# A change to a kernel

A Trainium2 kernel in Tile. Each change is traced through the code before it is run; then its result is given, and at the end why.

## The inputs

From the reference program:

~~~python
kernel_name = 'mk_seq_postln_d1_jaxref_r4_00c25b'
~~~

The reference program's inputs, by name, type and shape:

~~~text
L0_attn_hidden_states: float32 [8, 1024, 256]
L0_attn_Wq: float32 [256, 256]
L0_attn_bq: float32 [256]
L0_attn_Wk: float32 [256, 256]
L0_attn_bk: float32 [256]
L0_attn_Wv: float32 [256, 256]
L0_attn_bv: float32 [256]
L0_attn_Wo: float32 [256, 256]
L0_attn_bo: float32 [256]
L0_attn_gru_const: float32 [1, 16, 1, 1]
L0_attn_gru_W: float32 [8, 16]
L0_attn_gru_b: float32 [8]
L0_attn_rel_embed: float32 [80, 16]
L0_ffn_Wr: float32 [8, 256]
L0_ffn_W1: float32 [8, 256, 1024]
L0_ffn_b1: float32 [8, 1024]
L0_ffn_W2: float32 [8, 1024, 256]
L0_ffn_b2: float32 [8, 256]
L0_ffn_fw1: float32 [256, 1024]
L0_ffn_fb1: float32 [1024]
L0_ffn_fw2: float32 [1024, 256]
L0_ffn_fb2: float32 [256]
~~~

## The kernel

This version passes the check below. Parts that the changes do not touch are left out, as marked.

~~~python
import math
from contextlib import ExitStack
import numpy as np
import concourse.bass as bass
import concourse.tile as tile
from concourse import mybir
from concourse.masks import make_identity
from concourse._compat import with_exitstack
F32 = mybir.dt.float32
BF16 = mybir.dt.bfloat16
I32 = mybir.dt.int32
F32R = mybir.dt.float32r
AF = mybir.ActivationFunctionType
ALU = mybir.AluOpType
AX = mybir.AxisListType
PSUM = bass.MemoryType.PSUM
DRAM = bass.MemoryType.DRAM
P = 128
H, D = 16, 16
NG, HG = 4, 4
E = H * D
NE, TOP_K = 8, 2
FF = 1024
NBUCKET, MAX_DIST = 80, 200
CH = 512
REACH = 192
NEAR = 2
EDGE = (NEAR + 1) * P - 1
STRIP = 2 * EDGE + 2
WIN = P + 2 * REACH
HALF = P // 2
MWIN = (2 * NEAR + 1) * P - HALF
FAR_ROW, SHIFT_ROW = D, D + 8
PRODUCTS = ((0, 0), (0, 1), (0, 2), (1, 0), (1, 1), (2, 0))
R_FAR, R_SHIFT, R_ALL = 6 * D, 6 * D + 24, 6 * D + 26
HP = 2
LEAD = 21
SHIFT_AT = -LEAD % 16
DIVIDE_AT = 10
EPS = 1e-5
META = 5
M_TOK, M_PL, M_W = E, E + 1, E + 3
FAR_AWAY = 1 << 20
FULL, GRAN = 3, 256
def bucket_of(rel):
    rel = np.asarray(rel, np.int32)
    nb = NBUCKET // 2
    exact = nb // 2
    dist = np.abs(rel)
    large = np.log(np.maximum(dist, 1).astype(np.float32) / np.float32(exact))
    large = large / np.float32(math.log(MAX_DIST / exact)) * np.float32(nb - exact)
    large = np.minimum((np.float32(exact) + large).astype(np.int32), nb - 1)
    return (rel > 0) * nb + np.where(dist < exact, dist, large)
def capacity(tokens):
    return max(int(1.25 * (tokens * TOP_K / NE)), 4)
def fallback_rows(tokens):
    return max(-(-(tokens - capacity(tokens)) // P) * P, P)
@with_exitstack
def tile_attention_moe(
# ... lines 60 to 63 left out
    wk: bass.AP,
    wv: bass.AP,
    wo: bass.AP,
    bq: bass.AP,
# ... lines 68 to 73 left out
    rel: bass.AP,
    wr: bass.AP,
    w1: bass.AP,
    b1: bass.AP,
# ... lines 78 to 83 left out
):
    nc = tc.nc
    B, N, _ = x.shape
    T = B * N
    NI = N // P
    NCH = N // CH
    IPC = CH // P
    NK = E // P
    NF = FF // P
    CAP = capacity(T)
    assert CAP % P == 0 and N % CH == 0
    FB0 = NE * CAP
    ROWS = FB0 + fallback_rows(T)
    NT = T // P
    keep = ctx.enter_context(tc.tile_pool(name="keep", bufs=1))
    dram = ctx.enter_context(tc.tile_pool(name="dram", bufs=1, space=DRAM))
    xd = dram.tile([ROWS, E + META], F32, name="xd")
    yd = dram.tile([FB0 + 1, E], F32, name="yd")
    ident = keep.tile([P, P], F32, name="ident")
    make_identity(nc, ident)
    slot_i = [keep.tile([P, NT], I32, name=f"slot_i{k}") for k in range(TOP_K)]
    counts = keep.tile([P, NE + 1], I32, name="counts")
    neghalf = keep.tile([P, NI], F32, name="neghalf")
    nc.vector.memset(neghalf, -0.5)
    def layernorm(ypool, ys, outs, tag):
        n = len(ys)
        mv = ypool.tile([P, n, 2], F32, tag=f"mv{tag}", name="mv")
        for t, y in enumerate(ys):
            st = ypool.tile([P, 6], F32, tag=f"st{tag}", name="st")
            nc.vector.bn_stats(st, y)
            nc.vector.bn_aggr(mv[:, t, :], st)
        rstd = ypool.tile([P, n], F32, tag=f"rstd{tag}", name="rstd")
        nc.vector.tensor_scalar(rstd, mv[:, :, 1], EPS, None, ALU.add)
        rs = ypool.tile([P, n], F32, tag=f"rs{tag}", name="rs")
        nc.gpsimd.tensor_tensor(rs, rstd, neghalf[:, :n], ALU.pow)
        for t, (y, o) in enumerate(zip(ys, outs)):
            nc.vector.tensor_scalar(
                o, y, mv[:, t, 0:1], rs[:, t : t + 1], ALU.subtract, ALU.mult
            )
    with ExitStack() as at:
        cst = at.enter_context(tc.tile_pool(name="cst", bufs=1))
        perb = at.enter_context(tc.tile_pool(name="perb", bufs=2))
        once = at.enter_context(tc.tile_pool(name="once", bufs=1))
        work = at.enter_context(tc.tile_pool(name="work", bufs=2))
        rt = at.enter_context(tc.tile_pool(name="rt", bufs=1))
        ps_s = at.enter_context(tc.tile_pool(name="ps_s", bufs=2, space=PSUM))
        ps_m = at.enter_context(tc.tile_pool(name="ps_m", bufs=1, space=PSUM))
        ps_x = at.enter_context(tc.tile_pool(name="ps_x", bufs=1, space=PSUM))
        ps_o = at.enter_context(tc.tile_pool(name="ps_o", bufs=1, space=PSUM))
        UB = H // HP
        STEPS = NI * NCH
        UNITS = B * UB
        banks = [(ps_x, "bank")]
        def bank(name):
            pool, tag = banks[0]
            banks.append(banks.pop(0))
            return pool.tile([P, CH], F32, tag=tag, name=name)
        def load_x(b):
            xt = perb.tile([P, NI, E + META], F32, tag="xt", name=f"xt{b}")
            nc.sync.dma_start(
                out=xt[:, :, :E], in_=x[b].rearrange("(t p) e -> p t e", p=P)
            )
            batches[b].xt = xt
        def load_piece(b, n, tag="xp", bufs=3):
            xp = work.tile([P, 2, E], F32, tag=tag, name=f"xp{b}_{n}", bufs=bufs)
            nc.sync.dma_start(
                out=xp,
                in_=x[b, n * 2 * P : (n + 1) * 2 * P, :].rearrange(
                    "(t p) e -> p t e", p=P
                ),
            )
            return xp
        first_pieces = [load_piece(0, n) for n in range(3)]
        first_pieces.append(load_piece(0, 3, "rest", 2))
        emb = work.tile([NBUCKET, H], F32, tag="osb", name="emb", bufs=1)
        nc.sync.dma_start(out=emb, in_=rel)
        gb_ld = cst.tile([P, 2, 4], F32, name="gb_ld")
        nc.sync.dma_start(
            out=gb_ld.rearrange("p g o -> p (g o)"), in_=gru_b.to_broadcast([P, 8])
        )
        gw_ld = cst.tile([P, 2, 4], F32, name="gw_ld")
        nc.sync.dma_start(out=gw_ld.rearrange("p g o -> p (g o)"), in_=gru_w)
        gc_sb = cst.tile([P, H], F32, name="gc_sb")
        nc.sync.dma_start(out=gc_sb, in_=gru_c.to_broadcast([P, H]))
        wq_sb = cst.tile([P, NK, E], F32, name="wq_sb")
        wk_sb = cst.tile([P, NK, E], F32, name="wk_sb")
        bq_sb = cst.tile([P, NK], F32, name="bq_sb")
        bk_sb = cst.tile([P, NK], F32, name="bk_sb")
        for sb, src in ((wk_sb, wk), (wq_sb, wq)):
            for k in range(NK):
                nc.scalar.dma_start(
                    out=sb[:, k, :].rearrange("p (h d) -> p h d", d=D),
                    in_=src[k * P : (k + 1) * P, :].rearrange("p (h w) -> p h w", w=32)[
                        :, :, :D
                    ],
                )
        heads_b = dram.tile([2, H, D], F32, name="heads_b")
        nc.scalar.dma_start(
            out=heads_b[0], in_=kcl[8, :].rearrange("(h w) -> h w", w=32)[:, :D]
        )
        for g in range(H // HG):
            nc.scalar.dma_start(
                out=heads_b[1, g * HG : (g + 1) * HG, :],
                in_=bq[:, g].rearrange("(r w) -> r w", w=32)[:HG, :D],
            )
        for sb, which in ((bk_sb, 0), (bq_sb, 1)):
            nc.scalar.dma_start(
                out=sb,
                in_=heads_b[which].rearrange("h d -> (h d)").rearrange("(k p) -> p k", p=P),
            )
        wv_sb = cst.tile([P, NK, E], F32, name="wv_sb")
        wr_sb = cst.tile([P, NK, NE], F32, name="wr_sb")
        wo_sb = cst.tile([P, NK, E], F32, name="wo_sb")
        bo_sb = cst.tile([P, E], F32, name="bo_sb")
        bv_sb = cst.tile([P, E], F32, name="bv_sb")
        def later_weights():
            for sb, src in ((wv_sb, wv), (wr_sb, wr)):
                nc.sync.dma_start(out=sb, in_=src.rearrange("(k p) m -> p k m", p=P))
            nc.sync.dma_start(out=bv_sb, in_=bv.to_broadcast([P, E]))
            nc.sync.dma_start(out=bo_sb, in_=wo[D : D + 1, :].to_broadcast([P, E]))
            for h in range(H):
                k, r = divmod(h * D, P)
                nc.sync.dma_start(
                    out=wo_sb[r : r + D, k, :], in_=wo[h * 32 : h * 32 + D, :]
                )
        scale = 1.0 / math.sqrt(D)
        nc.vector.tensor_scalar(wq_sb, wq_sb, scale, None, ALU.mult)
        nc.vector.tensor_scalar(bq_sb, bq_sb, scale, None, ALU.mult)
        gs = cst.tile([P, 2], F32, name="gs")
        nc.vector.tensor_reduce(gs, gw_ld, AX.X, ALU.add)
        gb = cst.tile([P, 2], F32, name="gb")
        nc.vector.tensor_reduce(gb, gb_ld, AX.X, ALU.add)
        wg = cst.tile([P, NK, H, 2], F32, name="wg")
        nc.vector.tensor_copy(
            wg.rearrange("p k h g -> p (k h) g"),
            gs.unsqueeze(1).to_broadcast([P, NK * H, 2]),
        )
# ... lines 221 to 225 left out
        anti = cst.tile([P, P], F32, name="anti")
# ... lines 227 to 231 left out
        ones = cst.tile([P, P], F32, name="ones")
        nc.gpsimd.memset(ones, 1.0)
        later = cst.tile([P, P], F32, name="later")
# ... lines 235 to 239 left out
        sums = cst.tile([P, 4 * CH // 32], F32, name="sums")
        nc.vector.memset(sums[:32], 1.0)
        ones16 = cst.tile([P, P], BF16, name="ones16")
        nc.gpsimd.tensor_copy(ones16, ones)
        later16 = cst.tile([P, P], BF16, name="later16")
        nc.gpsimd.tensor_copy(later16, later)
        sel = cst.tile([12, 4, 32], BF16, name="sel")
# ... lines 247 to 252 left out
        rank = cst.tile([P, NE], F32, name="rank")
# ... lines 254 to 257 left out
        number = cst.tile([P, NI], F32, name="number")
# ... lines 259 to 262 left out
        stripd = dram.tile([H, STRIP], F32, name="stripd")
        stripb = dram.tile([2, H, STRIP], BF16, name="stripb")
        pe = bank("pe")
        nc.tensor.transpose(pe[:H, :NBUCKET], emb, ident[:NBUCKET, :NBUCKET])
        embT = cst.tile([H, NBUCKET], F32, name="embT")
        nc.vector.tensor_copy(embT, pe[:H, :NBUCKET])
        strip = work.tile([H, STRIP], F32, tag="bias", name="strip")
# ... lines 270 to 277 left out
        back = work.tile([H, STRIP], F32, tag="bias", name="back")
# ... lines 279 to 285 left out
        blocks = dram.tile([H, P, WIN], F32, name="blocks")
# ... lines 287 to 293 left out
        strip16 = work.tile([H, 2, STRIP], BF16, tag="biasb", name="strip16")
        nc.vector.memset(strip16, 0.0)
        nc.vector.tensor_copy(strip16[:, 0, : STRIP - HALF], strip[:, HALF:])
        nc.vector.tensor_tensor(
            strip16[:, 1, : STRIP - HALF], strip[:, : STRIP - HALF], strip[:, HALF:],
            ALU.subtract,
        )
        nc.sync.dma_start(out=stripb.rearrange("a h u -> h a u"), in_=strip16)
        far = bucket_of(np.arange(REACH + 1, N))
        farn = bucket_of(-np.arange(REACH + 1, N))
        assert len(set(far)) == 1 and len(set(farn)) == 1
        farb = cst.tile([P, 2, H], F32, name="farb")
        for side, bk in enumerate((int(farn[0]), int(far[0]))):
            nc.sync.dma_start(
                out=farb[:, side, :], in_=rel[bk : bk + 1, :].to_broadcast([P, H])
            )
        zero = cst.tile([P, 1, E + META], F32, name="zero")
        nc.gpsimd.memset(zero, 0.0)
        gd = [dram.tile([H, N], F32, name=f"gd{i}") for i in range(2)]
        qd = [dram.tile([3, E, N], BF16, name=f"qd{i}") for i in range(2)]
        kd = [dram.tile([3, E, N], BF16, name=f"kd{i}") for i in range(2)]
        dd = [dram.tile([3, E, N // 2], BF16, name=f"dd{i}") for i in range(2)]
        fd = [dram.tile([3, NI, H, N], BF16, name=f"fd{i}") for i in range(2)]
        eps_c = cst.tile([P, NI], F32, name="eps_c")
        nc.vector.memset(eps_c, EPS)
        zero16 = zero[:, 0, :E].bitcast(BF16)
        for t in fd:
            flat = t.rearrange("a j h n -> (a j h n)").rearrange(
# ... lines 322 to 326 left out
        QS = [cst.tile([R_ALL, HP, N], BF16, name=f"qs{i}") for i in range(3)]
        KS = [cst.tile([R_ALL, HP, N], BF16, name=f"ks{i}") for i in range(3)]
        KD = [cst.tile([R_SHIFT, HP, N // 2], BF16, name=f"ks_d{i}") for i in range(2)]
        pattern = once.tile([R_ALL, HP, N], F32, tag="oD", name="pattern")
# ... lines 331 to 334 left out
            for r in range(R_SHIFT, R_ALL):
                nc.sync.dma_start(out=pattern[r : r + 1, h, :], in_=kcr[8:9, :])
        assert B * NI <= 256
        incl = [cst.tile([P, NE + 1, NI], BF16, name=f"incl{i}") for i in range(2)]
        prefix = [cst.tile([P, 2 * NI], BF16, name=f"prefix{i}") for i in range(3)]
        for t in prefix:
            nc.vector.memset(t, 0.0)
        o_acc = ps_o.tile([P, CH], F32, name="o_acc")
        nc.vector.memset(o_acc, 0.0)
        later_weights()
        at.enter_context(tc.manual_schedule())
        def clearing():
            for rows in (xd[:, :], yd[1:, :]):
                per, width = rows.shape[0] // P, rows.shape[1]
                spread = rows.rearrange("(p n) e -> p n e", p=P)
                for lo in range(0, per, 4):
                    n = min(4, per - lo)
                    nc.sync.dma_start(
                        out=spread[:, lo : lo + n, :],
                        in_=zero[:, :, :width].to_broadcast([P, n, width]),
                    )
                    for _ in range(4):
                        yield
            nc.sync.dma_start(out=yd[0:1, :], in_=zero[0:1, 0, :E])
        def first_part(n, parts, rest):
            after(n, lambda: nc.scalar.copy(parts[:, 0, :], rest))
            after(n + 1, lambda: nc.gpsimd.tensor_tensor(
                rest, rest, parts[:, 0, :], ALU.subtract
            ))
        def second_part(n, parts, rest):
            after(n, lambda: nc.scalar.copy(parts[:, 1, :], rest))
            after(n + 1, lambda: nc.gpsimd.tensor_tensor(
                parts[:, 2, :], rest, parts[:, 1, :], ALU.subtract
            ))
        class Batch:
            pass
        def first_parts(parts, rest):
            nc.scalar.copy(parts[:, 0, :], rest)
            nc.gpsimd.tensor_tensor(rest, rest, parts[:, 0, :], ALU.subtract)
        def last_parts(parts, rest):
            nc.scalar.copy(parts[:, 1, :], rest)
            nc.gpsimd.tensor_tensor(parts[:, 2, :], rest, parts[:, 1, :], ALU.subtract)
        BANK, HELD, SLOW, FREE, ODD = range(5)
        waiting = []
        def after(n, what):
            waiting.append([n, what])
        def tick():
            for w in waiting:
                w[0] -= 1
            for w in [w for w in waiting if w[0] <= 0]:
                waiting.remove(w)
                w[1]()
        def prologue(b, pieces):
            me = batches[b]
            xT = once.tile([P, NK, N], F32, tag="xT", name=f"xT{b}")
            for n in range(NI // 2):
                yield BANK
                pt = bank("pt")
                ptv = pt.rearrange("p (k t n) -> p k t n", k=NK, t=2)
                for k in range(NK):
                    for t in range(2):
                        nc.tensor.transpose(
                            ptv[:, k, t, :], pieces[n][:, t, k * P : (k + 1) * P], ident
                        )
                yield HELD
                nc.scalar.copy(
                    xT[:, :, n * 2 * P : (n + 1) * 2 * P],
                    pt.rearrange("p (k n) -> p k n", k=NK),
                )
                if len(pieces) < NI // 2:
                    pieces.append(load_piece(b, len(pieces)))
            streams.start(gating(b, xT))
            yield from halves(b, xT, 0)
            v = perb.tile([P, NI, H, D + 1], F32, tag="v", name=f"v{b}")
            me.v = v
            nc.gpsimd.memset(v[:, :, :, D : D + 1], 1.0)
            for j in range(0, NI, 2):
                yield BANK
                pv = bank("pv")
                pvv = pv.rearrange("p (j e) -> p j e", j=2)
                for jj in range(2):
                    for k in range(NK):
                        nc.tensor.matmul(
                            pvv[:, jj, :],
                            xT[:, k, (j + jj) * P : (j + jj + 1) * P],
                            wv_sb[:, k, :],
                            start=(k == 0),
                            stop=(k == NK - 1),
                        )
                yield SLOW
                for jj in range(2):
                    nc.vector.tensor_tensor(
                        v[:, j + jj, :, 0:D],
                        pvv[:, jj, :].rearrange("p (h d) -> p h d", h=H),
                        bv_sb.rearrange("p (h d) -> p h d", h=H),
                        ALU.add,
                    )
            yield from halves(b, xT, 1)
        def gating(b, xT):
            me = batches[b]
            z = work.tile([P, NI, H, 2], F32, tag="z", name="z", bufs=1)
            for t in range(0, NI, 4):
                yield BANK
                pg = bank("pg")[:, : 8 * H].rearrange("p (t m) -> p t m", t=4)
                for tt in range(4):
                    for k in range(NK):
# ... lines 441 to 455 left out
            z = z.rearrange("p t h g -> p (t h) g")
            nc.scalar.activation(z, z, AF.Tanh, scale=0.5)
            yield FREE
            nc.gpsimd.tensor_scalar(z, z, 0.5, 0.5, ALU.mult, ALU.add)
            g3 = rt.tile([P, NI, 3, H], F32, tag="g", name="g")
# ... lines 461 to 474 left out
            yield BANK
            pr = bank("pr")
            nc.tensor.matmul(
                pr[:, : NI * H].rearrange("p (t h) -> p t h", t=NI), anti, g,
# ... lines 479 to 481 left out
            me.grev = rt.tile([P, NI, H], F32, tag="grev", name="grev", bufs=2)
            nc.scalar.copy(me.grev.rearrange("p t h -> p (t h)"), pr[:, : NI * H])
            for c in range(NCH):
                yield BANK
                pt = bank("pgt")[: 3 * H, :]
                for i in range(IPC):
                    nc.tensor.transpose(
# ... lines 489 to 493 left out
                gT = rt.tile([H, CH], F32, tag="gT", name="gT", bufs=2)
                nc.scalar.copy(gT, pt[:H, :])
                parts = work.tile([3 * H, 3, CH], BF16, tag="parts", name="parts", bufs=3)
                nc.scalar.copy(parts[:, 0, :], pt)
                yield SLOW
                rest = work.tile([3 * H, CH], F32, tag="rest", name="rest")
                nc.vector.tensor_tensor(rest, pt, parts[:, 0, :], ALU.subtract)
                def store(c=c, gT=gT, parts=parts):
                    nc.sync.dma_start(
# ... lines 503 to 520 left out
                second_part(1, parts, rest)
                after(3, store)
            def done():
                me.gated = True
            after(4, done)
        def halves(b, xT, m):
            me = batches[b]
            ms = slice(m * P, (m + 1) * P)
            for c in range(NCH):
                for w_sb, b_sb, dst in ((wk_sb, bk_sb, kd), (wq_sb, bq_sb, qd)):
                    yield BANK
                    cs = slice(c * CH, (c + 1) * CH)
                    bias = b_sb[:, m : m + 1]
                    pq = bank("pq")
                    for k in range(NK):
                        nc.tensor.matmul(
# ... lines 537 to 540 left out
                    parts = work.tile([P, 3, CH], BF16, tag="parts", name="parts", bufs=3)
                    nc.scalar.activation(
                        parts[:, 0, :], pq, AF.Identity, bias=bias, scale=1.0
                    )
                    pv = pq.rearrange("p (j a n) -> p j a n", a=2, n=HALF)
                    if dst is kd:
                        second = rt.tile([P, CH // 2], F32, tag="second", name="second")
                        sv = second.rearrange("p (j n) -> p j n", n=HALF)
                        nc.scalar.activation(
                            sv, pv[:, :, 1, :], AF.Identity, bias=bias, scale=1.0
                        )
                    yield SLOW
                    rest = work.tile([P, CH], F32, tag="rest", name="rest")
                    nc.vector.scalar_tensor_tensor(
                        rest, pq, bias, parts[:, 0, :], ALU.add, ALU.subtract
                    )
                    second_part(1, parts, rest)
                    after(3, lambda t=parts, dst=dst, cs=cs: nc.sync.dma_start(
                        out=dst[b % 2][:, ms, cs].rearrange("a r n -> r a n"), in_=t
                    ))
                    if dst is kd:
                        dif = rt.tile([P, CH // 2], F32, tag="dif", name="dif")
                        dparts = work.tile(
                            [P, 3, CH // 2], BF16, tag="dparts", name="dparts"
                        )
                        nc.vector.scalar_tensor_tensor(
                            dif.rearrange("p (j n) -> p j n", n=HALF),
                            pv[:, :, 0, :], bias, sv, ALU.add, ALU.subtract,
                        )
                        first_part(1, dparts, dif)
                        second_part(3, dparts, dif)
                        after(5, lambda t=dparts, c=c: nc.sync.dma_start(
                            out=dd[b % 2][
                                :, ms, c * (CH // 2) : (c + 1) * (CH // 2)
# ... lines 575 to 577 left out
            def done():
                me.rows = (m + 1) * P
            after(6, done)
        def add_bias(b, t):
            xt = batches[b].xt
            nc.gpsimd.tensor_tensor(
                xt[:, t : t + 2, :E], xt[:, t : t + 2, :E],
                bo_sb.unsqueeze(1).to_broadcast([P, 2, E]), ALU.add,
            )
        def epilogue(b, me):
# ... lines 588 to 605 left out
            mv = rt.tile([P, NI, 2], F32, tag="mva", name="mva")
            for t in range(NI):
                if t % 2 == 0:
                    yield FREE
                st = rt.tile([P, 6], F32, tag="sta", name="sta", bufs=2)
# ... lines 611 to 613 left out
            rs = rt.tile([P, NI], F32, tag="rsa", name="rsa")
            nc.gpsimd.tensor_tensor(rs, mv[:, :, 1], eps_c, ALU.add)
            nc.gpsimd.tensor_tensor(rs, rs, neghalf, ALU.pow)
            off = rt.tile([P, NI], F32, tag="offa", name="offa")
# ... lines 618 to 627 left out
            lg = rt.tile([P, NI, NE], F32, tag="lg", name="lg")
            for t in range(0, NI, 2):
# ... lines 630 to 638 left out
                x1T = rt.tile([P, 2, NK, P], F32, tag="x1T", name="x1T")
# ... lines 640 to 650 left out
            def small(tag, *shape):
                return rt.tile([P, *shape], F32, tag=tag, name=f"{tag}{b}")
            def over_e(a):
                return a.unsqueeze(2).to_broadcast([P, NI, NE])
# ... lines 655 to 707 left out
            def running(e):
                a, c = prefix[1][:, live], prefix[2][:, live]
                add(a, who, prefix[0][:, NI - 1 : 2 * NI - 1])
                add(c, a, prefix[1][:, NI - 2 : 2 * NI - 2])
                if b:
                    add(a, c, before[:, e, NI - 1 : NI].to_broadcast([P, NI]))
                    add(now[:, e, :], a, prefix[2][:, NI - 4 : 2 * NI - 4])
                else:
                    add(now[:, e, :], c, prefix[2][:, NI - 4 : 2 * NI - 4])
            def count(e):
                pc = bank("pc")[:, :NI]
                nc.tensor.matmul(pc, ones16, now[:, e, :], start=True, stop=False)
                nc.tensor.matmul(pc, later16, who, start=False, stop=True)
                return pc
# ... lines 722 to 777 left out
        def scatters(b, xt):
            for t in range(NI):
                col = b * NI + t
                for k in range(TOP_K):
                    yield ODD
                    nc.gpsimd.indirect_dma_start(
# ... lines 784 to 787 left out
                        in_=xt[:, t, :],
                        in_offset=None,
                    )
        batches = [Batch() for _ in range(B)]
        units = [Batch() for _ in range(UNITS)]
        def load_unit(u, which):
            b, hp = divmod(u, UB)
            assert batches[b].gated and batches[b].rows >= (hp + 1) * HP * D
            heads = slice(hp * HP * D, (hp + 1) * HP * D)
            if which == 2:
                nc.sync.dma_start(
                    out=QS[u % 3][R_FAR:R_SHIFT],
# ... lines 800 to 802 left out
                )
            src, dst = ((kd, KS[u % 3]), (dd, KD[u % 2]), (qd, QS[u % 3]))[which]
            for r, parts in enumerate(PRODUCTS):
                nc.sync.dma_start(
                    out=dst[r * D : (r + 1) * D],
                    in_=src[b % 2][parts[which != 2], heads, :].rearrange(
                        "(h d) n -> d h n", d=D
                    ),
                )
        def load_max_bias(u):
            hp = u % UB
            biasb = work.tile([P, HP * 2 * MWIN + HALF], BF16, tag="biasb", name=f"biasb{u}")
            view = biasb[:, : HP * 2 * MWIN].rearrange("p (h a u) -> p h a u", h=HP, a=2)
            sd = stripb[:, :, :]
            for a in range(2):
                nc.sync.dma_start(
                    out=view[:, :, a, :],
                    in_=bass.AP(
                        sd.tensor, sd.offset + (a * H + hp * HP) * STRIP,
                        [[1, P], [STRIP, HP], [1, MWIN]],
                    ),
                )
            units[u].biasb = biasb
        def clear_max_bias(u):
            view = units[u].biasb[:, : HP * 2 * MWIN].rearrange(
                "p (h a u) -> p h a u", h=HP, a=2
            )
            nc.gpsimd.memset(view[:HALF, :, :, :HALF], 0.0)
            nc.gpsimd.memset(view[HALF:, :, :, MWIN - HALF :], 0.0)
        def load_bias(u):
            hp = u % UB
            bias = work.tile([P, HP, WIN], F32, tag="bias", name=f"bias{u}")
            nc.sync.dma_start(
                out=bias,
                in_=blocks[hp * HP : (hp + 1) * HP, :, :].rearrange("h p u -> p h u"),
            )
            units[u].bias = bias
        SPLIT = 4
        def load_gates(u, which):
            b, hp = divmod(u, UB)
            lo, hi = (near(0)[0], near(SPLIT - 1)[1]) if which == 0 else (
                near(SPLIT)[0], near(NI - 1)[1]
            )
            gates = rt.tile([P, HP, hi - lo], F32, tag=f"gates{which}", name=f"gates{u}")
# ... lines 847 to 852 left out
            )
            if which == 0:
                units[u].gates, units[u].gb = {}, {}
            units[u].gates[which] = lo, gates
        def near(j):
            return max(j * P - REACH, 0), min((j + 1) * P + REACH, N)
        def gate_biases(u, j):
            me = units[u]
            lo, hi = near(j)
            off = lo - (j * P - REACH)
            at, gates = me.gates[int(j >= SPLIT)]
            gb_ = work.tile([P, HP, WIN], F32, tag="gb", name=f"gb{u}_{j}", bufs=4)
            nc.gpsimd.tensor_tensor(
                gb_[:, :, off : off + hi - lo],
                me.bias[:, :, off : off + hi - lo],
                gates[:, :, lo - at : hi - at],
                ALU.mult,
            )
            me.gb[j] = gb_
        def diagonal(u, i):
            b, hp = divmod(u, UB)
            dg = work.tile([P, HP, P], BF16, tag="dgb", name=f"dgb{u}_{i}", bufs=8)
            nc.gpsimd.tensor_tensor(
                dg,
                anti.unsqueeze(1).to_broadcast([P, HP, P]),
                batches[b].grev[:, i, hp * HP : (hp + 1) * HP]
                .unsqueeze(2)
                .to_broadcast([P, HP, P]),
                ALU.mult,
            )
            return dg
# ... lines 884 to 907 left out
        def max_first(m):
# ... lines 909 to 916 left out
            if n == 0:
                me.mh = rt.tile([P, HP, NI], F32, tag="mh", name=f"mh{u}", bufs=2)
            me.over = rt.tile([P, CH], F32, tag="over", name="over", bufs=2)
            pm = ps_m.tile([P, CH], F32, tag="pm1", name="pm1")
            half_scores(m, 1, pm)
            nc.scalar.activation(me.over, pm, AF.Relu)
        def max_second(m, common=False):
            pm = bank("pm") if common else ps_m.tile([P, CH], F32, tag="pm0", name="pm0")
            half_scores(m, 0, pm)
            units[m // STEPS].rest = pm
        def max_fold(m):
# ... lines 928 to 930 left out
            nc.vector.tensor_tensor_reduce(
                out=me.over,
                in0=me.rest,
                in1=me.over,
                scale=1.0,
                scalar=-3.0e38,
                op0=ALU.add,
# ... lines 938 to 940 left out
        def shift(u):
            me = units[u]
            pmr = bank("pmr")
            nc.tensor.transpose(
                pmr[: HP * NI, :P], me.mh.rearrange("p h i -> p (h i)"), ident
            )
            yield HELD
            rows = rt.tile([HP * NI, 2, P], BF16, tag="row", name=f"row{u}", bufs=2)
            nc.scalar.mul(rows[:, 0, :], pmr[: HP * NI, :P], -1.0)
            yield SLOW
            nc.vector.scalar_tensor_tensor(
                rows[:, 1, :], pmr[: HP * NI, :P], -1.0, rows[:, 0, :],
                ALU.mult, ALU.subtract,
            )
            def store():
                for a in range(2):
                    nc.sync.dma_start(
                        out=QS[u % 3][R_SHIFT + a : R_SHIFT + a + 1].rearrange(
                            "o h (i q) -> o (h i) q", q=P
                        ),
                        in_=rows[:, a, :],
                    )
            after(1, store)
        def scores(u, j, c):
            me = units[u]
            qs, ks = QS[u % 3], KS[u % 3]
            me.sc = ps_s.tile([P, HP, CH], F32, tag="sc", name=f"sc{u}_{j}")
            for h in range(HP):
                nc.tensor.matmul(
                    me.sc[:, h, :],
                    ks[:, h, j * P : (j + 1) * P],
                    qs[:, h, c * CH : (c + 1) * CH],
                    start=True,
                    stop=True,
                )
        def exps(u, j, c):
# ... lines 977 to 988 left out
            pr = work.tile([P, HP, CH], F32, tag="pr", name=f"pr{u}_{j}", bufs=5)
            nc.scalar.activation(pr, sc, AF.Exp)
            me.pr = (me.pr if c else []) + [pr]
        def products(u, j, prs):
            b, hp = divmod(u, UB)
            for c in range(NCH):
                for h in range(HP):
                    r = (c * HP + h) * 32
                    nc.tensor.matmul(
                        o_acc[r : r + D + 1, :],
                        batches[b].v[:, j, hp * HP + h, :],
                        prs[c][:, h, :],
                        start=(j == 0),
                        stop=(j == NI - 1),
                    )
        def take_outputs(u):
            me = units[u]
            me.osb = work.tile([P, CH], F32, tag="osb", name=f"osb{u}", bufs=1)
            nc.scalar.copy(me.osb, o_acc)
            def move_sums():
                for a in range(3):
                    nc.sync.dma_start(
                        out=sums[(a + 1) * 32 : (a + 2) * 32, :],
                        in_=me.osb[D::32, :].rearrange("r (p n) -> r p n", p=8),
                    )
            def first():
                nc.vector.reciprocal(sums, sums)
                me.rp = rt.tile([P, 4 * CH // 32], BF16, tag="rp", name=f"rp{u}")
                nc.vector.tensor_copy(me.rp, sums)
            def others():
                nc.vector.tensor_tensor(sums[64:], sums[64:], me.rp[64:], ALU.subtract)
                nc.vector.tensor_copy(me.rp[64:], sums[64:])
                nc.vector.tensor_tensor(me.rp[96:], sums[96:], me.rp[96:], ALU.subtract)
            def move_back():
                me.recs = rt.tile([12, CH], BF16, tag="recs", name=f"recs{u}")
                nc.sync.dma_start(
                    out=me.recs.rearrange("q (p n) -> q p n", p=8), in_=me.rp[32:]
                )
            after(1, move_sums)
            after(3, first)
            after(4, others)
            after(5, move_back)
        def divide(u):
            b, hp = divmod(u, UB)
            me = units[u]
            pb = bank("pb")
            nc.tensor.matmul(
                pb, sel.rearrange("p h m -> p (h m)"), me.recs, start=True, stop=True
            )
            yield SLOW
            nc.vector.tensor_tensor(me.osb, me.osb, pb, ALU.mult)
            def store():
                if hp == 0:
                    batches[b].oD = once.tile([P, NK, N], F32, tag="oD", name=f"oD{b}")
                oD = batches[b].oD
                k, r0 = divmod(hp * HP * D, P)
                for c in range(NCH):
                    for h in range(HP):
                        r = (c * HP + h) * 32
                        nc.sync.dma_start(
                            out=oD[r0 + h * D : r0 + (h + 1) * D, k, c * CH : (c + 1) * CH],
                            in_=me.osb[r : r + D, :],
                        )
            after(1, store)
        OVER = 5
        class Streams:
            def __init__(self):
                self.of = []
                self.own = []
                self.holder = None
                self.read = None
                self.moved = []
            def start(self, *gens):
                started = ([g, next(g, OVER)] for g in gens)
                self.of = self.of + [st for st in started if st[1] != OVER]
            def go(self, st):
                st[1] = next(st[0], OVER)
                self.moved.append(st)
                self.holder = st if st[1] in (HELD, SLOW) else None
            def held(self):
                self.moved = []
                self.read = None
                if self.holder:
                    self.read = self.holder[1]
                    self.go(self.holder)
            def free(self, odd=True):
                tick()
                for st in list(self.of):
                    if (st[1] == FREE or odd and st[1] == ODD) and st not in self.moved:
                        holder = self.holder
                        self.go(st)
                        self.holder = holder
                self.of = [st for st in self.of if st[1] != OVER]
            def bank(self, others=True):
                if self.holder:
                    return
                if self.own:
                    self.go([self.own.pop(0), BANK])
                    return
                for st in self.of:
                    if others and st[1] == BANK and st not in self.moved:
                        self.go(st)
                        self.of.sort(key=lambda x: x is st)
                        break
            def step(self):
                self.held()
                self.free()
                self.bank()
            def drain(self):
                while self.of or self.own or self.holder or waiting:
                    self.step()
        streams = Streams()
        for u in range(2):
            load_max_bias(u)
        load_bias(0)
        batches[0].rows, batches[0].gated = 0, False
        streams.start(prologue(0, first_pieces))
        while batches[0].rows < P or not batches[0].gated:
            streams.step()
        for t in KS:
            nc.gpsimd.tensor_copy(t[R_FAR:], pattern[R_FAR:])
        for t in KD:
            nc.gpsimd.memset(t[R_FAR:], 0.0)
        clear = clearing()
        for u in range(2):
            for which in range(3):
                load_unit(u, which)
            clear_max_bias(u)
        for which in range(2):
            load_gates(0, which)
        for m in range(LEAD):
            if m:
                max_fold(m - 1)
            if m == STEPS:
                streams.drain()
                streams.own.append(shift(0))
            streams.held()
            max_first(m)
            streams.free()
            streams.bank()
            max_second(m)
        streams.drain()
        for j in range(2):
            gate_biases(0, j)
        G = UNITS * STEPS
        def rows(b):
            yield FREE
            load_x(b)
            for _ in range(3):
                yield FREE
            for t in range(0, NI, 2):
                if t % 4 == 0:
                    yield FREE
                add_bias(b, t)
        def begin(b):
            if b + 1 < B:
                batches[b + 1].rows, batches[b + 1].gated = 0, False
                yield FREE
                pieces = [load_piece(b + 1, n) for n in range(3)]
                yield FREE
                yield FREE
                yield from prologue(b + 1, pieces)
        for g in range(G + 12):
            u, s = divmod(g, STEPS)
            j, c = divmod(s, NCH)
            b, sb = divmod(g, UB * STEPS)
            m = g + LEAD
            if g < G:
                if sb == 14:
                    assert not streams.of or streams.of[0][0].__name__ == "scatters"
                    if b:
                        streams.start(epilogue(b - 1, batches[b - 1]))
                    streams.start(begin(b))
                if sb == 60:
                    streams.start(rows(b))
                if u + 2 < UNITS:
                    for which, at_ in enumerate((3, 4, 6)):
                        if s == at_:
                            load_unit(u + 2, which)
                    if s == 1:
                        load_max_bias(u + 2)
                    if s == 7:
                        clear_max_bias(u + 2)
                if u + 1 < UNITS:
                    if s == 0:
                        load_bias(u + 1)
                    for which, at_ in enumerate((8, 15)):
                        if s == at_:
                            load_gates(u + 1, which)
                if m <= G:
                    max_fold(m - 1)
# ... lines 1180 to 1189 left out
            if c == 1 and g < G:
                prs = units[u].pr
            if u and s == DIVIDE_AT:
                streams.own.append(divide(u - 1))
            if s == SHIFT_AT and u + 1 < UNITS:
                streams.own.append(shift(u + 1))
            behind = c == 0 and streams.read == SLOW
            others = s + 1 != SHIFT_AT
            if not behind:
                streams.bank(others)
            if m < G and g < G:
                max_second(m, c == 0 and not behind and not streams.holder)
            if behind:
                streams.bank(others)
            if g < G and c == 0:
                gu, gj = divmod(g // 2 + 2, NI)
                if gu < UNITS:
                    gate_biases(gu, gj)
            if u and s == 1:
                take_outputs(u - 1)
            next(clear, None)
        banks += [(ps_m, "pm0"), (ps_m, "pm1")]
        streams.start(epilogue(B - 1, batches[B - 1]))
        streams.drain()
    with ExitStack() as ex:
        wpool = ex.enter_context(tc.tile_pool(name="wpool", bufs=2))
        tok = ex.enter_context(tc.tile_pool(name="tok", bufs=4))
        hid = ex.enter_context(tc.tile_pool(name="hid", bufs=2))
        sm = ex.enter_context(tc.tile_pool(name="sm", bufs=3))
        ps_t = ex.enter_context(tc.tile_pool(name="ps_t", bufs=2, space=PSUM))
        ps_h = ex.enter_context(tc.tile_pool(name="ps_h", bufs=4, space=PSUM))
        ps_y = ex.enter_context(tc.tile_pool(name="ps_y", bufs=2, space=PSUM))
        b1_sb = wpool.tile([P, NE + 1, NF], F32, name="b1_sb", bufs=1)
        nc.sync.dma_start(out=b1_sb, in_=b1)
        place1 = wpool.tile([P, IPC], F32, name="place1", bufs=1)
# ... lines 1225 to 1229 left out
        def load_rows(row, size, tag="xs", bufs=3):
            xs = tok.tile(
                [P, size // P, E + META], F32, tag=tag, name=f"xs{row}", bufs=bufs
            )
            nc.sync.dma_start(
                out=xs,
                in_=xd[row : row + size, :].rearrange("(t p) e -> p t e", p=P),
            )
            return xs
        def chunk(e, row, size, xs, w1_sb, w2_sb, b2_sb):
            n = size // P
            xsT = hid.tile([P, NK, CH], F32, tag="xsT", name=f"xsT{row}")
            for k in range(NK):
                pt = ps_t.tile([P, CH], F32, tag="pt", name=f"pt{row}_{k}")
                for t in range(n):
                    nc.tensor.transpose(
                        pt[:, t * P : (t + 1) * P], xs[:, t, k * P : (k + 1) * P], ident
                    )
                nc.scalar.copy(xsT[:, k, :size], pt[:, :size])
            def small(tag, dt=F32):
                return sm.tile([P, IPC], dt, tag=tag, name=f"{tag}{row}")[:, :n]
            ends = []
            for k in range(TOP_K):
                end = small(f"end{k}")
                nc.vector.scalar_tensor_tensor(
                    end, xs[:, :n, M_PL + k], float(row), place1[:, :n],
                    ALU.subtract, ALU.is_equal,
                )
                if e < NE:
# ... lines 1259 to 1270 left out
            )
            nc.vector.tensor_scalar(dst, dst, float(FAR_AWAY), None, ALU.add)
            dst_i = small("dst_i", I32)
            nc.vector.tensor_copy(dst_i, dst)
            if e < NE:
                def pick(tag, a, b_):
                    t0, t1 = small(tag), small(tag + "t")
                    nc.vector.tensor_tensor(t0, ends[0], a, ALU.mult)
                    nc.vector.tensor_tensor(t1, ends[1], b_, ALU.mult)
                    nc.vector.tensor_tensor(t0, t0, t1, ALU.add)
                    return t0
# ... lines 1282 to 1286 left out
                for t in range(n):
                    gy = sm.tile([P, E], F32, tag="gy", name=f"gy{row}_{t}", bufs=4)
                    nc.gpsimd.indirect_dma_start(
                        out=gy,
                        out_offset=None,
                        in_=yd[:, :],
                        in_offset=bass.IndirectOffsetOnAxis(ap=oth_i[:, t : t + 1], axis=0),
# ... lines 1294 to 1298 left out
            hT = hid.tile([P, NF, CH], F32, tag="hT", name=f"hT{row}")
            for f in range(NF):
                ph = ps_h.tile([P, CH], F32, tag="ph", name=f"ph{row}_{f}")
# ... lines 1302 to 1309 left out
                nc.scalar.activation(
                    hT[:, f, :size], ph[:, :size], AF.Gelu, bias=b1_sb[:, e, f : f + 1],
                    scale=1.0,
                )
            ys = tok.tile([P, IPC, E], F32, tag="ys", name=f"ys{row}")
            for t in range(n):
                py = ps_y.tile([P, E], F32, tag="py", name=f"py{row}_{t}")
# ... lines 1317 to 1328 left out
                o = tok.tile([P, E], F32, tag="o", name=f"o{row}_{t}", bufs=4)
# ... lines 1330 to 1337 left out
                nc.gpsimd.indirect_dma_start(
                    out=of,
                    out_offset=bass.IndirectOffsetOnAxis(ap=dst_i[:, t : t + 1], axis=0),
                    in_=o,
                    in_offset=None,
                    bounds_check=T - 1,
                    oob_is_err=False,
                )
        def weights(e, s1, s2, sb):
            w1_sb = wpool.tile([P, NK, FF], F32, tag="w1", name=f"w1_{e}")
            w2_sb = wpool.tile([P, NF, E], F32, tag="w2", name=f"w2_{e}")
            b2_sb = wpool.tile([P, E], F32, tag="b2", name=f"b2_{e}")
            nc.scalar.dma_start(out=w1_sb, in_=s1.rearrange("(k p) f -> p k f", p=P))
            nc.scalar.dma_start(out=w2_sb, in_=s2.rearrange("(f p) e -> p f e", p=P))
            nc.scalar.dma_start(out=b2_sb, in_=sb.to_broadcast([P, E]))
            return w1_sb, w2_sb, b2_sb
        def expert_weights(e):
            if e < NE:
                return weights(e, w1[e], w2[e], b2[e : e + 1, :])
            return weights(NE, fw1, fw2, fb2)
        def some_chunks(e, off, sizes, count, xs, ws):
            with tc.If(count > off):
                n = sizes[0] // P
                chunk(e, e * CAP + off, sizes[0], xs[:, :n], *ws)
                if sizes[1:]:
                    some_chunks(e, off + sizes[0], sizes[1:], count, xs[:, n:], ws)
# ... lines 1364 to 1366 left out
        for e in range(NE):
            count = nc.values_load(counts[0:1, e : e + 1])
            for c in range(FULL):
                if c < FULL - 1:
                    then = load_rows(e * CAP + (c + 1) * CH, CH)
                else:
                    then = load_rows(e * CAP + FULL * CH, rest, "xr", 1)
                    first = load_rows((e + 1) * CAP, CH)
                chunk(e, e * CAP + c * CH, CH, xs, *ws)
                if c == 0:
                    ahead = expert_weights(e + 1)
                xs = then
            some_chunks(e, FULL * CH, [GRAN] * (rest // GRAN), count, xs, ws)
            ws, xs = ahead, first
        count = nc.values_load(counts[0:1, NE : NE + 1])
        with tc.If(count > 0):
# ... lines 1383 to 1388 left out
def laid_out(inputs):
    i = {k.split("_", 2)[2] if k.startswith("L0_") else k: np.asarray(v) for k, v in inputs.items()}
    def padded(wT):
        w = np.zeros((E, H, 32), wT.dtype)
        w[:, :, :D] = wT.reshape(E, H, D)
        return w.reshape(E, H * 32)
# ... lines 1395 to 1407 left out
    kcr[8] = 1
    b1 = np.concatenate([i["b1"], i["fb1"][None]]).reshape(NE + 1, FF // P, P)
    laid = {
        "x": i["hidden_states"],
        "wq": padded(i["Wq"].T),
        "wk": padded(i["Wk"].T),
        "wv": i["Wv"].T,
        "wo": wo.reshape(H * 32, E),
        "bq": bq.reshape(NG, P).T,
        "kcl": kcl.reshape(9, H * 32),
        "kcr": kcr,
        "bv": i["bv"][None],
        "gru_w": np.tile(i["gru_W"].T, (P // D, 1)),
        "gru_b": i["gru_b"][None],
        "gru_c": i["gru_const"].reshape(1, H),
        "rel": i["rel_embed"],
        "wr": i["Wr"].T,
        "w1": i["W1"],
        "b1": b1.transpose(2, 0, 1),
# ... lines 1427 to 1429 left out
        "fw2": i["fw2"],
        "fb2": i["fb2"][None],
    }
    return {f"in_{k}_dram": np.ascontiguousarray(v) for k, v in laid.items()}
def kernel(**inputs):
# ... lines 1435 to 1439 left out
    args = [
        nc.dram_tensor(name, a.shape, mybir.dt.from_np(a.dtype), kind="ExternalInput").ap()
# ... lines 1442 to 1444 left out
    args.append(nc.dram_tensor("out_0_dram", shape, F32, kind="ExternalOutput").ap())
# ... lines 1446 to 1450 left out
~~~

## The check

Each version is built for the chip and then run in the instruction-level simulator with its race detector on. The run must end, and the outputs must be finite and agree with the reference within bounds. A version can fail by a data race, a semaphore race, a deadlock, NaN or inf, wrong values, a read of memory that it has not written, or a refusal by the build. The simulator fills memory that was never written with NaN and refuses most reads of bytes that still belong to an earlier tile. Tile gives a tile its slot at its first write; tiles of one tag take their slots in the order in which the code first writes them, while other ready work may be reordered; a deadlock over slots is found when the kernel is built. The race detector takes semaphore waits and drains, with what follows from them, as order. Queue order serves between TensorE's matmuls and transposes, except in the row-tile case below; on another engine it does not order a compute instruction's write after an earlier compute instruction's read, whatever the distance. It also counts as data races, when nothing orders them, two engines on one PSUM bank and 32-partition quadrant, reads included; two matmuls from different row tiles of one tiling mode into one bank and quadrant; and two Pool instructions in which different Q7 cores both read or both write the same 16 partitions, the cores being counted from each operand's start partition. A wait on an engine's compute instruction covers its earlier compute instructions. Most reads of SBUF or PSUM bytes last written under another tensor's name are refused, padding included.

## Change 1, to the kernel above

~~~diff
--- before.py
+++ after.py
@@ -36,7 +36,7 @@
 HP = 2
 LEAD = 21
 SHIFT_AT = -LEAD % 16
-DIVIDE_AT = 10
+DIVIDE_AT = 12
 EPS = 1e-5
 META = 5
 M_TOK, M_PL, M_W = E, E + 1, E + 3
@@ -155,6 +155,8 @@
             return xp
         first_pieces = [load_piece(0, n) for n in range(3)]
         first_pieces.append(load_piece(0, 3, "rest", 2))
+        zero = cst.tile([P, 1, E + META], F32, name="zero")
+        nc.gpsimd.memset(zero, 0.0)
         emb = work.tile([NBUCKET, H], F32, tag="osb", name="emb", bufs=1)
         nc.sync.dma_start(out=emb, in_=rel)
         gb_ld = cst.tile([P, 2, 4], F32, name="gb_ld")
@@ -186,20 +188,16 @@
                 out=heads_b[1, g * HG : (g + 1) * HG, :],
                 in_=bq[:, g].rearrange("(r w) -> r w", w=32)[:HG, :D],
             )
-        for sb, which in ((bk_sb, 0), (bq_sb, 1)):
-            nc.scalar.dma_start(
-                out=sb,
-                in_=heads_b[which].rearrange("h d -> (h d)").rearrange("(k p) -> p k", p=P),
-            )
         wv_sb = cst.tile([P, NK, E], F32, name="wv_sb")
         wr_sb = cst.tile([P, NK, NE], F32, name="wr_sb")
         wo_sb = cst.tile([P, NK, E], F32, name="wo_sb")
         bo_sb = cst.tile([P, E], F32, name="bo_sb")
         bv_sb = cst.tile([P, E], F32, name="bv_sb")
         def later_weights():
-            for sb, src in ((wv_sb, wv), (wr_sb, wr)):
-                nc.sync.dma_start(out=sb, in_=src.rearrange("(k p) m -> p k m", p=P))
+            nc.sync.dma_start(out=wv_sb, in_=wv.rearrange("(k p) m -> p k m", p=P))
             nc.sync.dma_start(out=bv_sb, in_=bv.to_broadcast([P, E]))
+        def last_weights():
+            nc.sync.dma_start(out=wr_sb, in_=wr.rearrange("(k p) m -> p k m", p=P))
             nc.sync.dma_start(out=bo_sb, in_=wo[D : D + 1, :].to_broadcast([P, E]))
             for h in range(H):
                 k, r = divmod(h * D, P)
@@ -208,7 +206,6 @@
                 )
         scale = 1.0 / math.sqrt(D)
         nc.vector.tensor_scalar(wq_sb, wq_sb, scale, None, ALU.mult)
-        nc.vector.tensor_scalar(bq_sb, bq_sb, scale, None, ALU.mult)
         gs = cst.tile([P, 2], F32, name="gs")
         nc.vector.tensor_reduce(gs, gw_ld, AX.X, ALU.add)
         gb = cst.tile([P, 2], F32, name="gb")
@@ -307,8 +304,11 @@
             nc.sync.dma_start(
                 out=farb[:, side, :], in_=rel[bk : bk + 1, :].to_broadcast([P, H])
             )
-        zero = cst.tile([P, 1, E + META], F32, name="zero")
-        nc.gpsimd.memset(zero, 0.0)
+        for sb, which in ((bk_sb, 0), (bq_sb, 1)):
+            nc.sync.dma_start(
+                out=sb,
+                in_=heads_b[which].rearrange("h d -> (h d)").rearrange("(k p) -> p k", p=P),
+            )
         gd = [dram.tile([H, N], F32, name=f"gd{i}") for i in range(2)]
         qd = [dram.tile([3, E, N], BF16, name=f"qd{i}") for i in range(2)]
         kd = [dram.tile([3, E, N], BF16, name=f"kd{i}") for i in range(2)]
@@ -341,6 +341,7 @@
             nc.vector.memset(t, 0.0)
         o_acc = ps_o.tile([P, CH], F32, name="o_acc")
         nc.vector.memset(o_acc, 0.0)
+        nc.vector.tensor_scalar(bq_sb, bq_sb, scale, None, ALU.mult)
         later_weights()
         at.enter_context(tc.manual_schedule())
         def clearing():
@@ -1012,22 +1013,22 @@
                         in_=me.osb[D::32, :].rearrange("r (p n) -> r p n", p=8),
                     )
             def first():
-                nc.vector.reciprocal(sums, sums)
                 me.rp = rt.tile([P, 4 * CH // 32], BF16, tag="rp", name=f"rp{u}")
-                nc.vector.tensor_copy(me.rp, sums)
+                nc.scalar.copy(me.rp, sums)
+                nc.gpsimd.tensor_tensor(sums[64:], sums[64:], me.rp[64:], ALU.subtract)
             def others():
-                nc.vector.tensor_tensor(sums[64:], sums[64:], me.rp[64:], ALU.subtract)
-                nc.vector.tensor_copy(me.rp[64:], sums[64:])
-                nc.vector.tensor_tensor(me.rp[96:], sums[96:], me.rp[96:], ALU.subtract)
+                nc.scalar.copy(me.rp[64:], sums[64:])
+                nc.gpsimd.tensor_tensor(me.rp[96:], sums[96:], me.rp[96:], ALU.subtract)
             def move_back():
                 me.recs = rt.tile([12, CH], BF16, tag="recs", name=f"recs{u}")
                 nc.sync.dma_start(
                     out=me.recs.rearrange("q (p n) -> q p n", p=8), in_=me.rp[32:]
                 )
             after(1, move_sums)
-            after(3, first)
-            after(4, others)
-            after(5, move_back)
+            after(3, lambda: nc.vector.reciprocal(sums, sums))
+            after(4, first)
+            after(5, others)
+            after(8, move_back)
         def divide(u):
             b, hp = divmod(u, UB)
             me = units[u]
@@ -1102,6 +1103,8 @@
             load_max_bias(u)
         load_bias(0)
         batches[0].rows, batches[0].gated = 0, False
+        own_banks = [(ps_m, "pm0"), (ps_m, "pm1")]
+        banks += own_banks
         streams.start(prologue(0, first_pieces))
         while batches[0].rows < P or not batches[0].gated:
             streams.step()
@@ -1109,6 +1112,7 @@
             nc.gpsimd.tensor_copy(t[R_FAR:], pattern[R_FAR:])
         for t in KD:
             nc.gpsimd.memset(t[R_FAR:], 0.0)
+        banks = [(ps_x, "bank")]
         clear = clearing()
         for u in range(2):
             for which in range(3):
@@ -1128,6 +1132,7 @@
             streams.bank()
             max_second(m)
         streams.drain()
+        last_weights()
         for j in range(2):
             gate_biases(0, j)
         G = UNITS * STEPS
@@ -1208,7 +1213,7 @@
             if u and s == 1:
                 take_outputs(u - 1)
             next(clear, None)
-        banks += [(ps_m, "pm0"), (ps_m, "pm1")]
+        banks += own_banks
         streams.start(epilogue(B - 1, batches[B - 1]))
         streams.drain()
     with ExitStack() as ex:
~~~

### Trace

1. Hunks in order.
- `DIVIDE_AT` goes from 10 to 12. This sets the step at which `divide(u - 1)` is queued, and `divide` touches `recs`, `osb`, a common bank and `oD`.
- `zero` and its memset move up, ahead of `emb`.
- The `bk_sb`/`bq_sb` loads leave the scalar queue and move to sync, after `farb`. The scaling of `bq_sb` moves to after the `o_acc` memset.
- `later_weights` keeps wv and bv. `last_weights` takes wr, bo and wo, and is called after the first drain.
- `take_outputs` moves its copies to ScalarE and its subtractions to Pool. The delays become 3, 4, 5 and 8.
- `own_banks` lends `pm0` and `pm1` to the opening prologue. `banks` is then rebound, and `own_banks` is added again at the end.

2. `zero`. Is every reader behind the memset? The readers include `zero16`, `clearing` and the fills of `fd`. All are traced later than the new place, under the same tile name. This closes at `nc.gpsimd.memset(zero, 0.0)`.

3. `bk_sb` and `bq_sb`. Their source `heads_b` is written by scalar DMAs and now read by sync DMAs. Completion across queues needs a semaphore. `heads_b` is a tile of the `dram` pool, so the dependency is tracked as a read after a write. `bq_sb` is scaled after its load and before `streams.start(prologue(0, first_pieces))`, whose `halves` takes `bias = b_sb[:, m : m + 1]`. It is scaled exactly once, because the earlier line is removed. The values are unchanged.

4. The late weights. The printed reader of `bo_sb` is `add_bias`, started by `rows(b)` at `sb == 60`. `last_weights()` is traced before the main loop. `wo_sb` and `wr_sb` serve the epilogue, started at `sb == 14` only when `b` is nonzero, and again at the end. The prologue reads wk, wq, wv and, in `gating`, presumably `wg`; part of `gating` is left out. No printed line reads the three earlier.

5. The banks. PSUM holds `ps_s` 2 x 2 banks, `ps_m` 2, `ps_x` 1 and `ps_o` 1, eight in all, with no growth. `bank` reads `banks` from the enclosing function, so the rebinding is seen. Could the prologue still hold `pm1` when `max_first(0)` takes it? The printed HELD and SLOW points are resumed by `streams.held()`, which the LEAD loop calls before `max_first(m)`. In the printed parts, each of the prologue's banks is read out in full at that one resume. The left-out part of `gating` cannot be judged. `banks += own_banks` at the end restores what was there before.

6. The sums arithmetic. The old sequence was rp = bf16(s), then s[64:] -= rp, rp[64:] = s, and rp[96:] = s - rp. The new one gives the same three parts. Pool operands `sums` and `me.rp` are in SBUF, so the Pool rule on PSUM is not met. Both start at partition 64 or 96, and each pair starts on the same partitions. Consecutive Pool instructions use the same cores for the same partitions, and a ScalarE copy lies between them. Tile places the waits.

7. Timing of `recs`. `take_outputs(u - 1)` is called at s=1. Ticks then follow at s=2 `move_sums`, s=4 reciprocal, s=5 `first`, s=6 `others` and s=9 `move_back`. With division at 10 that would leave one step. With 12 it is comfortable.

8. The divide against the shift. With 16 steps per unit (STEPS = NI * NCH, consistent with `SHIFT_AT = -LEAD % 16` = 11), the shift is queued at s=11 and begun by `streams.bank`. At s=12 it moves from HELD to SLOW, so `bank` returns at `if self.holder` and the queued divide remains in `own`. At s=13 the shift ends and the divide issues its matmul. At s=14 the multiply runs, with the store one tick later. The next write of the single `osb` slot is at s=1 of the next unit, after that store. In a middle unit this is in order.

9. The middle batch edge. `epilogue(b - 1, ...)` is started at `sb == 14`, now the very step in which unit 7's multiply and store are traced. Whether the epilogue touches `oD` before its first yield is in left-out lines. If it yields first, the tick in that step's `free` comes ahead of it. This stays open.

10. The last unit. Does `divide(UNITS - 1)` still get queued? It needs u = UNITS and s == DIVIDE_AT. The loop is `for g in range(G + 12):` with G = UNITS * STEPS, so g ends at G + 11. There u, s = divmod(G + 11, 16) = (UNITS, 11). The steps of the tail are s = 0 to 11. The passing constant 10 was met at g = G + 10. The new constant 12 needs g = G + 12, which the range excludes. The loop bound is not in the diff.

11. What follows. `take_outputs(UNITS - 1)` does run at s=1, and `move_back` at s=9, but nothing in `streams.own` uses `recs`. `streams.drain()` runs only what was queued. The only printed writer of `oD` is the `store` inside `divide`. For hp = 7, `k, r0 = divmod(hp * HP * D, P)` gives divmod(224, 128) = (1, 96). So `oD[96:128, 1, :]` of the last batch is never written. The tile itself exists, from hp = 0.

12. What those bytes hold. `oD` is `once.tile([P, NK, N], F32, tag="oD")` with one slot, shared with `pattern` and any earlier batch's `oD`. Both are 8192 bytes per partition. The bytes are therefore an earlier tile's, or never written on partitions 122 to 127 if only `pattern` came before. `epilogue(B - 1, batches[B - 1])` must contract all 256 rows of attention output with `wo_sb`. Its lines 588 to 605 are left out, but no other source for the heads 14 and 15 is printed. That read takes bytes not written under this tile's name.

13. Weighing. The missed last divide is certain on every schedule. The remaining open places (the left-out parts of `gating` and the epilogue's first lines) are only possible faults, and the second would be of the same kind. The forecast is a refused read of `oD` rows 96 to 127 in the final epilogue: stale or unwritten data, met before any output comparison.

Verdict before the run: it reads memory that it has not written, or goes out of bounds (chance of passing: 4 in 100).

### Result

The version read memory that it had not written, or went out of bounds.

~~~text
RuntimeError: Attempt to read data for sbuf tensor oD7_25632 (id: 3979) accessed memory that's potentially conflicting with
  - oD6_22239 (line 1043, id: 3454)
~~~

## Trying a fix

Steps 10 to 12 found this. `oD7_25632` (id 3979) is the last batch's tile; `oD6_22239` (line 1043, id 3454) held the slot before. `DIVIDE_AT = 12` needs g = G + 12, which `range(G + 12)` excludes. A bound tied to `DIVIDE_AT` keeps the later divide.

~~~diff
--- before.py
+++ after.py
@@ -1154,5 +1154,5 @@
                 yield FREE
                 yield from prologue(b + 1, pieces)
-        for g in range(G + 12):
+        for g in range(G + DIVIDE_AT + 2):
             u, s = divmod(g, STEPS)
             j, c = divmod(s, NCH)
~~~

The tail now ends at s = 13: the divide is queued and issues its matmul at 12, then multiplies and stores at 13, before the last epilogue starts. That restores the old margin of two steps. The printed loads and scores stay behind g < G or m < G. The two added steps also pass through left-out lines, likely guarded too. A race or wrong value that the refused read hid remains the main risk. Chance of passing: 88 in 100.

The patched version passed the check.

The pass confirms that the divide reaches the last unit and bears out the forecast; the patched version was not run on a chip. The patch cures the fault, adds no wait of its own and keeps all of change 1. It gives up only a tail two steps shorter. That left-out lines tolerate those steps was a guess, which the pass supports. Queuing `divide(UNITS - 1)` before `streams.start(epilogue(B - 1, batches[B - 1]))` would be another place, not run; its multiply and `store` would then fall in `streams.drain()`, and whether the epilogue reads `oD` only after them rests on left-out lines.

## Why change 1 failed

The rule is the check's: most reads of bytes last written under another tile's name are refused. What protected the rows before the change was that `DIVIDE_AT = 10` was met inside `for g in range(G + 12):`, with one step to spare for the multiply and the `store`.

A chip would be harmed too, by the code: nothing else printed writes those rows, so heads 14 and 15 of the last batch would come from the previous batch (not run).

The trace in hindsight. Step 10 decided it, and steps 11 and 12 carried it to the message.

Step 5 is false in "each of the prologue's banks is read out in full at that one resume". In `halves`, `pq` is read by `nc.scalar.activation` before `yield SLOW` and by `scalar_tensor_tensor` after it; `pt` in `gating` is likewise read on both sides. Step 1 is false in "called after the first drain": with `LEAD = 21` the loop already drains at `if m == STEPS:` (m = 16), and `last_weights()` follows the later drain, after the loop; nothing in the forecast rested on this.

Step 6 is false in "Consecutive Pool instructions use the same cores for the same partitions". The cores are counted from each operand's start partition, so partitions 96 to 111 fall to the third core in the subtraction on `sums[64:]` and to the first in the one on `sums[96:]`. What keeps the two apart is the ScalarE copy between them: it reads what the first wrote, and the second reads what it writes, so each waits for the one before.

The patched version passes, which settles step 5's doubt about `pm1` at `max_first(0)`, and step 9's about the epilogue at `sb == 14`, for the simulator. Steps 4 and 12 rested on left-out epilogue lines for the use of `wr_sb` and `wo_sb`.

To carry over. When a constant that marks a step of a software pipeline is raised, check that the tail of the loop still reaches that step for the last unit. Here the 12 in `range(G + 12)` had to exceed `DIVIDE_AT`.
